# A change to a kernel

A Trainium2 kernel in Tile for eight cores. Each change is traced through the code before it is run; then its result is given, and at the end why.

## The inputs

From the reference program:

~~~python
kernel_name = 'mk_adaln_d1_jaxref_r8_784c1a'
~~~

The reference program's inputs, by name, type and shape, before any split over the cores:

~~~text
L0_attn_x: bfloat16 [4, 512, 128]
L0_attn_Wq: bfloat16 [128, 128]
L0_attn_Wk: bfloat16 [128, 128]
L0_attn_Wv: bfloat16 [128, 128]
L0_attn_Wg: bfloat16 [128, 128]
L0_attn_Wo: bfloat16 [128, 128]
L0_attn_gn_w: bfloat16 [128]
L0_attn_gn_b: bfloat16 [128]
L0_ffn_W1: bfloat16 [8, 128, 256]
L0_ffn_b1: bfloat16 [8, 256]
L0_ffn_W3: bfloat16 [8, 128, 256]
L0_ffn_b3: bfloat16 [8, 256]
L0_ffn_W2: bfloat16 [8, 256, 128]
L0_ffn_b2: bfloat16 [8, 128]
L0_ffn_Wg: bfloat16 [128, 8]
L0_ffn_bg: bfloat16 [8]
L0_ffn_Wf: bfloat16 [128, 128]
L0_ffn_bf: bfloat16 [128]
L0_c: bfloat16 [4, 128]
L0_wmod: bfloat16 [128, 768]
~~~

## The kernel

This version passes the check below.

~~~python
import numpy as np
import ml_dtypes
from concourse import bass, mybir
from concourse.libnrt import PhysicalAddress, get_dma_mask_from_physical, logical_to_physical_core_id
F32 = mybir.dt.float32
BF16 = mybir.dt.bfloat16
ALU = mybir.AluOpType
ACTF = mybir.ActivationFunctionType
PSUM = bass.MemoryType.PSUM
_BD = ("core_a", "core_b")
def input_shard_spec():
    return {
        "L0_attn_x": (_BD, None, None),
        "L0_c": (_BD, None),
    }
def _tables():
    bf = ml_dtypes.bfloat16
    P = np.arange(128)
    head = P // 8
    d = P % 8
    ident = np.eye(128)
    perm = np.zeros((128, 128))
    for h in range(16):
        for i in range(4):
            perm[h * 8 + i + 4, h * 8 + i] = -1.0
            perm[h * 8 + i, h * 8 + i + 4] = 1.0
    same = (head[:, None] == head[None, :]).astype(np.float64)
    b8 = same / 8.0
    cent = ident - b8
    mean = np.full((128, 128), 1.0 / 128.0)
    causal = (P[:, None] % 32 <= np.arange(32)[None, :]).astype(np.float64)
    smask = (((P % 32) // 8)[:, None] == np.arange(4)[None, :]).astype(np.float64)
    con1 = np.concatenate([ident, perm, cent], axis=1)
    con2 = np.concatenate(
        [np.repeat(smask, 32, axis=1), ident - mean, mean, b8] + [causal] * 8 + [same, same], axis=1
    )
    inv = 1.0 / 10000.0 ** (np.arange(0, 8, 2) / 8.0)
    f = inv[d % 4]
    gam = 1.0 - 2.0 ** (-5.0 - head)
    lg = np.log(gam)
    def tab(t, sign, scale):
        ang = t[None, :] * f[:, None]
        w = np.exp(sign * t[None, :] * lg[:, None]) * scale
        return np.stack([np.cos(ang) * w, np.sin(ang) * w], axis=1)
    t = np.arange(256, dtype=np.float64)
    q = tab(t, 1.0, 8 ** -0.5)
    k = tab(t, -1.0, 1.0)
    rope = np.stack([k, q], axis=1).reshape(128, 1024)
    dyn = np.zeros((2, 128, 768))
    dyn[0, :, 0:128] = ident
    dyn[1, :, 128:256] = ident
    pk = tab(t - 256.0, -1.0, 1.0)
    dyn[1, :, 256:] = pk.transpose(2, 1, 0).reshape(128, 512)
    return con1.astype(bf), con2.astype(bf), rope.astype(bf), dyn.reshape(256, 768).astype(bf)
def kernel(tc, ins, outs):
    nc = tc.nc
    con1_np, con2_np, rope_np, dyn_np = _tables()
    con1_d = nc.inline_tensor(con1_np, name="kcon1")
    con2_d = nc.inline_tensor(con2_np, name="kcon2")
    rope_d = nc.inline_tensor(rope_np, name="krope")
    dyn_d = nc.inline_tensor(dyn_np, name="kdyn")
    with tc.tile_pool(name="wp", bufs=1) as wp, tc.tile_pool(name="pp", bufs=1, space=PSUM) as pp:
        def sb(shape, dt, name, tag=None, bufs=None):
            if tag is None:
                return wp.tile(shape, dt, name=name)
            return wp.tile(shape, dt, name=name, tag=tag, bufs=bufs)
        def bank(i, name, shape=(128, 512)):
            return pp.tile(list(shape), F32, name=name, tag="bank%d" % i)
        V, S, G, T = nc.vector, nc.scalar, nc.gpsimd, nc.tensor
        mm = T.matmul
        with tc.manual_schedule():
            x = sb([128, 2, 2, 128], BF16, "x")
            cT = sb([128, 1], BF16, "cT")
            con1 = sb([128, 384], BF16, "con1")
            wmod = sb([128, 768], BF16, "wmod")
            wk = sb([128, 128], BF16, "wk")
            wq = sb([128, 128], BF16, "wq")
            dyn = sb([128, 768], BF16, "dyn")
            rope = sb([128, 2, 2, 256], BF16, "rope")
            wv = sb([128, 128], BF16, "wv")
            wg = sb([128, 128], BF16, "wg")
            con2 = sb([128, 1024], BF16, "con2")
            ld = nc.sync.dma_start
            ld(out=x[:], in_=ins["L0_attn_x"][0].rearrange("(k p j) d -> p k j d", k=2, j=2))
            ld(out=cT[:], in_=ins["L0_c"].rearrange("o d -> d o"))
            ld(out=con1[:], in_=con1_d[:, :])
            ld(out=wv[:], in_=ins["L0_attn_Wv"][:, :])
            ld(out=rope[:].rearrange("p a b c -> p (a b c)"), in_=rope_d[:, :])
            ld(out=con2[:], in_=con2_d[:, :])
            half = S.partition_id() % 2
            S.dma_start(out=dyn[:], in_=dyn_d[bass.ds(half * 128, 128), :])
            S.preload_act_table_set("natural_log_exp_and_others")
            G.dma_start(out=wmod[:], in_=ins["L0_wmod"][:, :])
            G.dma_start(out=wk[:], in_=ins["L0_attn_Wk"][:, :])
            G.dma_start(out=wg[:], in_=ins["L0_attn_Wg"][:, :])
            G.dma_start(out=wq[:], in_=ins["L0_attn_Wq"][:, :])
            ident, perm, cent = con1[:, 0:128], con1[:, 128:256], con1[:, 256:384]
            sel = [dyn[:, 0:128], dyn[:, 128:256]]
            smask = con2[:, 0:128].rearrange("p (s j) -> p s j", s=4)
            cen2, mean2, b8 = con2[:, 128:256], con2[:, 256:384], con2[:, 384:512]
            emask = con2[:, 512:1024]
            same = con2[:, 768:896]
            wo = sb([128, 128], BF16, "wo")
            gnw = sb([128, 1], BF16, "gnw")
            gnb = sb([128, 1], BF16, "gnb")
            fg = sb([128, 8], BF16, "fg")
            b1 = sb([128, 8, 2], BF16, "b1")
            b3 = sb([8, 256], BF16, "b3")
            bgz = sb([128, 8], BF16, "bgz")
            bf = sb([1, 128], BF16, "bf")
            bfz = sb([128, 128], BF16, "bfz")
            b2 = sb([8, 128], BF16, "b2")
            w1 = sb([128, 8, 256], BF16, "w1")
            w3 = sb([128, 8, 256], BF16, "w3")
            w2 = sb([128, 8, 2, 128], BF16, "w2")
            wf = sb([128, 128], BF16, "wf")
            epsc = sb([128, 1], F32, "epsc")
            onec = sb([128, 1], F32, "onec")
            ones = sb([128, 256], BF16, "ones")
            vblk = sb([128, 8, 4, 4, 8], BF16, "vblk")
            V.memset(ones[:], 1.0)
            V.memset(epsc[:], 1e-5)
            V.memset(onec[:], 1.0)
            V.memset(bgz[:], 0.0)
            V.memset(bfz[:], 0.0)
            V.memset(vblk[:], 0.0)
            near = sb([128, 3, 256], BF16, "near")
            far = sb([128, 4, 256], BF16, "far")
            V.memset(near[:], 0.0)
            V.memset(far[:], 0.0)
            b3z = sb([128, 256], BF16, "b3z")
            b1z = sb([128, 256], BF16, "b1z")
            b1r = sb([2, 256], BF16, "b1r")
            G.memset(b1z[:], 0.0)
            sbz = sb([128, 15], BF16, "sbz")
            G.memset(b3z[:], 0.0)
            G.memset(sbz[:], 0.0)
            ld(out=wo[:], in_=ins["L0_attn_Wo"][:, :])
            ld(out=gnb[:], in_=ins["L0_attn_gn_b"].rearrange("(d o) -> d o", o=1))
            ld(out=gnw[:], in_=ins["L0_attn_gn_w"].rearrange("(d o) -> d o", o=1))
            ld(out=wf[:], in_=ins["L0_ffn_Wf"][:, :])
            ld(out=w3[:], in_=ins["L0_ffn_W3"].rearrange("e d h -> d e h"))
            ld(out=w1[:], in_=ins["L0_ffn_W1"].rearrange("e d h -> d e h"))
            ld(out=b3[:], in_=ins["L0_ffn_b3"][:, :])
            ld(out=b1r[:], in_=ins["L0_ffn_b1"][0:2, :])
            ld(out=b1[:], in_=ins["L0_ffn_b1"].rearrange("e (p b) -> p e b", b=2))
            ld(out=fg[:], in_=ins["L0_ffn_Wg"][:, :])
            ld(out=bgz[0:1, :], in_=ins["L0_ffn_bg"].rearrange("(o e) -> o e", o=1))
            ld(out=bf[:], in_=ins["L0_ffn_bf"].rearrange("(o d) -> o d", o=1))
            ld(out=w2[:], in_=ins["L0_ffn_W2"].rearrange("e (p b) o -> p e b o", b=2))
            ld(out=b2[:], in_=ins["L0_ffn_b2"][:, :])
            dum = [bank(2, "dum")]
            def keep_warm(n):
                for _ in range(n):
                    mm(dum[0][:, 0:256], ones[:, 0:128], ones[:], start=True, stop=True, skip_group_check=True)
            keep_warm(14)
            cc = sb([128, 1], F32, "cc")
            ce = sb([128, 3], F32, "ce")
            scf = sb([128, 1], F32, "scf")
            sc = sb([128, 2], BF16, "sc")
            st = sb([128, 4, 6], F32, "st")
            mv = sb([128, 4, 2], F32, "mv")
            x4 = x[:].rearrange("p k j d -> p (k j) d")
            V.tensor_scalar(cc[:], cT[:], -80.0, None, ALU.max)
            S.activation(ce[:, 0:1], cc[:], ACTF.Exp, scale=-1.0)
            lnv = sb([128, 4], F32, "lnv")
            rs = sb([128, 4], F32, "rs")
            def rstd(k):
                S.activation(lnv[:, k::2], mv[:, k::2, 1], ACTF.Ln, bias=epsc[:])
                return lambda: S.activation(rs[:, k::2], lnv[:, k::2], ACTF.Exp, scale=-0.5)
            xn = sb([128, 2, 2, 128], BF16, "xn")
            xn4 = xn[:].rearrange("p k j d -> p (k j) d")
            def norm(t):
                V.tensor_scalar(
                    xn4[:, t, :], x4[:, t, :], mv[:, t, 0:1], rs[:, t:t + 1], ALU.subtract, ALU.mult
                )
            V.bn_stats(st[:, 0, :], x4[:, 0, :])
            V.bn_stats(st[:, 2, :], x4[:, 2, :])
            V.bn_aggr(mv[:, 0, :], st[:, 0, :])
            V.bn_aggr(mv[:, 2, :], st[:, 2, :])
            S.activation(ce[:, 1:2], ce[:, 0:1], ACTF.Ln, bias=onec[:])
            exp02 = rstd(0)
            S.activation(ce[:, 2:3], ce[:, 1:2], ACTF.Exp, scale=-1.0)
            exp02()
            V.bn_stats(st[:, 1, :], x4[:, 1, :])
            V.bn_stats(st[:, 3, :], x4[:, 3, :])
            V.bn_aggr(mv[:, 1, :], st[:, 1, :])
            V.bn_aggr(mv[:, 3, :], st[:, 3, :])
            exp13 = rstd(1)
            exp13()
            V.tensor_tensor(sc[:, 0:1], cc[:], ce[:, 2:3], ALU.mult)
            V.tensor_tensor(scf[:], cc[:], ce[:, 2:3], ALU.mult)
            norm(0)
            norm(2)
            V.tensor_tensor(sc[:, 1:2], scf[:], sc[:, 0:1], ALU.subtract)
            norm(1)
            norm(3)
            pw1 = bank(1, "pw1")
            mm(pw1[:, 0:256], wk[:], con1[:, 0:256], start=True, stop=True)
            keep_warm(2)
            kqT = sb([128, 2, 2, 128], BF16, "kqT")
            pmod = bank(0, "pmod")
            for i, j in enumerate((0, 1, 3, 4)):
                mm(pmod[:, i:i + 1], wmod[:, j * 128:(j + 1) * 128], sc[:, 0:1], start=True, stop=(j not in (1, 4)))
                if j in (1, 4):
                    mm(pmod[:, i:i + 1], ident, ones[:, 0:1], start=False, stop=True)
            mod = sb([128, 4], F32, "mod")
            S.copy(mod[:], pmod[:, 0:4])
            pw2 = bank(7, "pw2")
            vgT = sb([128, 2, 128], BF16, "vgT")
            gabs = sb([128, 129], F32, "gabs")
            gsgn = sb([128, 129], F32, "gsgn")
            gr = sb([128, 129], F32, "gr")
            pxt = [bank(3, "pxt0"), bank(5, "pxt1")]
            pxp = bank(6, "pxp")
            hm = sb([128, 256], BF16, "hm")
            hp = sb([128, 2, 128], BF16, "hp")
            for j in range(2):
                for k in range(2):
                    mm(pxt[j][:, 0:128], xn[:, k, j, :], sel[k], start=(k == 0), stop=(k == 1))
            for j in range(2):
                mm(pxp[:, 128 * j:128 + 128 * j], xn[:, 0, j, :], ident, start=True, stop=True)
            pmg = bank(0, "pmg")
            for k in range(2):
                mm(pmg[:, 0:1], wmod[:, 256:384], sc[:, k:k + 1], start=(k == 0), stop=(k == 1))
            for k in range(2):
                mm(
                    pmg[:, 1:129], sc[:, k:k + 1].to_broadcast([128, 128]), wmod[:, 640:768],
                    start=(k == 0), stop=(k == 1),
                )
            pw1q = bank(2, "pw1q")
            mm(pw1q[:, 0:256], wq[:], con1[:, 0:256], start=True, stop=True)
            mm(pw2[:, 0:128], wv[:], cent, start=True, stop=True)
            mm(pw2[:, 128:256], wg[:], ident, start=True, stop=True)
            S.activation(hm[:, 0::2], pxt[0][:, 0:128], ACTF.Identity, bias=mod[:, 0:1], scale=mod[:, 1:2])
            S.copy(kqT[:, 0].rearrange("p r d -> p (r d)"), pw1[:, 0:256])
            V.tensor_scalar(hm[:, 1::2], pxt[1][:, 0:128], mod[:, 1:2], mod[:, 0:1], ALU.mult, ALU.add)
            S.activation(gabs[:], pmg[:, 0:129], ACTF.Abs, scale=2.0)
            S.copy(kqT[:, 1].rearrange("p r d -> p (r d)"), pw1q[:, 0:256])
            S.copy(vgT[:].rearrange("p a d -> p (a d)"), pw2[:, 0:256])
            S.activation(
                hp[:].rearrange("p j k -> p (j k)"), pxp[:, 0:256], ACTF.Identity,
                bias=mod[:, 0:1], scale=mod[:, 1:2],
            )
            V.tensor_scalar(gsgn[:], pmg[:, 0:129], 0.0, 0.5, ALU.is_ge, ALU.subtract)
            G.tensor_copy(sbz[:, 7:8], mod[:, 2:3])
            xc = sb([128, 4, 128], BF16, "xc")
            for t in range(4):
                G.tensor_scalar(xc[:, t, :], x4[:, t, :], mv[:, t, 0:1], None, ALU.subtract)
            pk = bank(4, "pk")
            pq = bank(5, "pq")
            pgt = bank(3, "pgt")
            gcl = sb([128, 256], F32, "gcl")
            for r in range(2):
                mm(pk[:, r * 256:r * 256 + 256], kqT[:, 0, r, :], hm[:], start=True, stop=True)
            for r in range(2):
                mm(pq[:, r * 256:r * 256 + 256], kqT[:, 1, r, :], hm[:], start=True, stop=True)
            pvr = bank(1, "pvr")
            mm(pgt[:, 0:256], vgT[:, 1, :], hm[:], start=True, stop=True)
            graw = sb([128, 256], F32, "graw")
            S.copy(graw[:], pgt[:, 0:256])
            wvs = vgT[:, 0, :].rearrange("p (g s e) -> p g s e", g=4, s=4)
            for c in range(8):
                for s in range(4):
                    mm(
                        pvr[32 * s:32 * s + 32, 32 * c:32 * c + 32], hm[:, 32 * c:32 * c + 32], wvs[:, :, s, :],
                        start=True, stop=True,
                    )
            pkp = bank(6, "pkp")
            for j in range(2):
                mm(
                    pkp[:, j * 256:j * 256 + 256], hp[:, j, :], kqT[:, 0].rearrange("p r d -> p (r d)"),
                    start=True, stop=True,
                )
            pv = bank(7, "pv")
            for j in range(2):
                mm(pv[:, 256 + j * 128:384 + j * 128], hp[:, j, :], vgT[:, 0, :], start=True, stop=True)
            for t in range(2):
                mm(pv[:, t * 128:t * 128 + 128], hm[:, t * 128:t * 128 + 128], vgT[:, 0, :], start=True, stop=True)
            km = sb([128, 2, 256], BF16, "km")
            kr = sb([128, 256], BF16, "kr")
            kz = sb([128, 8, 4, 32], BF16, "kz")
            qm = sb([128, 2, 256], BF16, "qm")
            qr = sb([128, 256], BF16, "qr")
            V.tensor_tensor(km[:].rearrange("p a b -> p (a b)"), pk[:], rope[:, 0].rearrange("p a b -> p (a b)"), ALU.mult)
            V.tensor_tensor(qm[:].rearrange("p a b -> p (a b)"), pq[:], rope[:, 1].rearrange("p a b -> p (a b)"), ALU.mult)
            V.tensor_tensor(kr[:], km[:, 0, :], km[:, 1, :], ALU.add)
            G.tensor_tensor(qr[:], qm[:, 0, :], qm[:, 1, :], ALU.add)
            V.tensor_tensor(
                kz[:],
                kr[:].rearrange("p (c j) -> p c j", c=8).unsqueeze(2).to_broadcast([128, 8, 4, 32]),
                smask.unsqueeze(1).to_broadcast([128, 8, 4, 32]),
                ALU.mult,
            )
            kp = sb([128, 2, 2, 128], BF16, "kp")
            V.tensor_tensor(kp[:].rearrange("p j r d -> p (j r d)"), pkp[:], dyn[:, 256:768], ALU.mult)
            V.scalar_tensor_tensor(gr[:], gabs[:], 0.5, gsgn[:], ALU.max, ALU.mult)
            vt = sb([128, 4, 128], BF16, "vt")
            sg = sb([128, 256], F32, "sg")
            kt = sb([128, 2, 128], BF16, "kt")
            def vcopy(s):
                r = slice(32 * s, 32 * s + 32)
                S.copy(vblk[r, :, :, s, :], pvr[r, 0:256].rearrange("p (c g e) -> p c g e", c=8, g=4))
            vcopy(0)
            vcopy(1)
            S.copy(vt[:].rearrange("p t d -> p (t d)"), pv[:])
            pkt = pp.tile([128, 2, 128], BF16, name="pkt", tag="bank0")
            for t in range(2):
                T.transpose(pkt[:, t, :], kr[:, t * 128:(t + 1) * 128], ident)
            S.copy(kt[:], pkt[:])
            vcopy(2)
            vcopy(3)
            gate = sb([128, 256], F32, "gate")
            gnbf = sb([128, 1], F32, "gnbf")
            gbz = sb([128, 256], BF16, "gbz")
            b1f = sb([128, 8, 2], F32, "b1f")
            G.tensor_copy(gnbf[:], gnb[:])
            G.tensor_scalar(gcl[:], graw[:], -80.0, None, ALU.max)
            w1v = w1[:].rearrange("p e (h b) -> p e b h", b=2)
            w3v = w3[:].rearrange("p e (h b) -> p e b h", b=2)
            pb = bank(2, "pb")
            def shift3(e):
                mm(
                    pb[0:8, 0:256], sbz[:, 7 - e:15 - e], w3[:, e, :],
                    start=(e == 0), stop=(e == 7), skip_group_check=True,
                )
            psc = [bank(i, "psc%d" % g) for g, i in enumerate((3, 4, 5, 7))]
            for c in range(8):
                for g in range(4):
                    r = slice(32 * g, 32 * g + 32)
                    cs = slice(32 * c, 32 * c + 32)
                    mm(psc[g][:, cs], kz[r, c].rearrange("p s j -> p (s j)"), qr[r, cs], start=True, stop=True)
            for t in range(2):
                for g in range(4):
                    r = slice(32 * g, 32 * g + 32)
                    if t == 1 and g == 3:
                        continue
                    mm(psc[g][:, 256 + t * 128:384 + t * 128], kt[r, t, :], vt[r, t, :], start=True, stop=True)
            pst = bank(0, "pst")
            n = 0
            for j in range(2):
                for r in range(2):
                    mm(pst[:, 0:128], kp[:, j, r, :], vt[:, 2 + j, :], start=(n == 0), stop=(n == 3))
                    n += 1
            woL = sb([128, 2, 128], BF16, "woL")
            for e in range(4):
                shift3(e)
            at = sb([128, 4, 512], BF16, "at")
            sts = sb([128, 128], BF16, "sts")
            ats3 = sb([128, 384], BF16, "ats3")
            ats2 = sb([128, 512], BF16, "ats2")
            V.tensor_tensor(at[:, 0, :], psc[0][:], emask, ALU.mult)
            S.copy(ats3[:], psc[3][:, 0:384])
            G.tensor_tensor(at[:, 3, 0:384], ats3[:], emask[:, 0:384], ALU.mult)
            wog = sb([128, 128], BF16, "wog")
            G.tensor_scalar(wog[:], wo[:], gr[:, 0:1], None, ALU.mult)
            S.copy(ats2[:], psc[2][:])
            S.activation(sg[:], gcl[:], ACTF.Exp, scale=-1.0)
            S.activation(sg[:], sg[:], ACTF.Ln, bias=onec[:])
            S.activation(sg[:], sg[:], ACTF.Exp, scale=-1.0)
            V.tensor_tensor(at[:, 1, :], psc[1][:], emask, ALU.mult)
            V.tensor_tensor(at[:, 2, :], ats2[:], emask, ALU.mult)
            V.tensor_tensor(sts[:], pst[:, 0:128], same, ALU.mult)
            V.tensor_tensor(gate[:], gcl[:], sg[:], ALU.mult)
            wfg = sb([128, 128], BF16, "wfg")
            G.tensor_tensor(wfg[:], wf[:], gr[:, 1:129], ALU.mult)
            G.tensor_tensor(bfz[0:1, :], bf[:], gr[0:1, 1:129], ALU.mult)
            G.tensor_scalar(gbz[:], gate[:], gnbf[:], None, ALU.mult)
            pob = bank(6, "po")
            po = pob[:, 0:256]
            for n, gs in enumerate(((0, 1), (3, 2))):
                for g in gs:
                    for t in range(2):
                        lo = t * 128 + g * 32 + 32
                        if lo < 256:
                            mm(
                                po[:, lo:256], at[:, g, 256 + t * 128:384 + t * 128], qr[:, lo:256],
                                start=(g == 0 and t == 0), stop=False, skip_group_check=True,
                            )
                if n == 1:
                    mm(po, sts[:], qr[:], start=False, stop=False, skip_group_check=True)
                for c in range(8):
                    cs = slice(32 * c, 32 * c + 32)
                    for g in gs:
                        mm(
                            po[32 * g:32 * g + 32, cs], vblk[:, c, g].rearrange("p s e -> p (s e)"), at[:, g, cs],
                            start=False, stop=(n == 1), skip_group_check=True,
                        )
            pwo = bank(1, "pwo")
            mm(pwo[:, 0:128], wog[:], ident, start=True, stop=True)
            mm(pwo[:, 128:256], wog[:], cen2, start=True, stop=True)
            sq = sb([128, 256], BF16, "sq")
            S.activation(sq[:], po, ACTF.Square)
            S.copy(woL[:].rearrange("p a d -> p (a d)"), pwo[:, 0:256])
            az = sb([128, 256], BF16, "az")
            V.scalar_tensor_tensor(az[:], po, gnw[:], gate[:], ALU.mult, ALU.mult)
            for e in range(4, 8):
                shift3(e)
            pfb = bank(7, "pf")
            pf = pfb[:, 0:256].rearrange("p (j d) -> p j d", j=2)
            for j in range(2):
                for k in range(2):
                    mm(pf[:, j, :], sel[k], x[:, k, j, :], start=(j == 0 and k == 0), stop=False, skip_group_check=True)
                mm(pf[:, j, :], ones[:, 0:128], bfz[:], start=False, stop=False, skip_group_check=True)
            pvar = bank(0, "pvar")
            mm(pvar[:, 0:256], b8, sq[:], start=True, stop=True)
            pwf = bank(5, "pwf")
            w2T = sb([128, 4, 128], BF16, "w2T")
            w2g = sb([128, 2, 2, 128], BF16, "w2g")
            for i in range(4):
                mm(pwf[:, i * 128:i * 128 + 128], w2[:, 6 + i // 2, i % 2, :], ident, start=True, stop=True)
            for e in range(2):
                mm(
                    pb[0:2, 256:512], sbz[:, 7 - e:9 - e], w1[:, e, :],
                    start=False, stop=(e == 1), skip_group_check=True,
                )
            lv = sb([128, 256], F32, "lv")
            rz = sb([128, 256], BF16, "rz")
            S.activation(lv[:], pvar[:, 0:256], ACTF.Ln, bias=epsc[:])
            S.activation(rz[:], lv[:], ACTF.Exp, scale=-0.5)
            z = sb([128, 256], BF16, "z")
            V.tensor_tensor(z[:], az[:], rz[:], ALU.mult)
            V.tensor_tensor(b3z[0:8, :], pb[0:8, 0:256], b3[:], ALU.add)
            V.tensor_tensor(b1z[0:2, :], pb[0:2, 256:512], b1r[:], ALU.add)
            pxc = bank(1, "pxc")
            xcv = pxc[:, 0:256].rearrange("d (p j) -> d j p", j=2)
            for j in range(2):
                for k in range(2):
                    mm(
                        xcv[:, j, :], xc[:, 2 * k + j, :], sel[k],
                        start=(j == 0 and k == 0), stop=False, skip_group_check=True,
                    )
            mm(pxc[:, 0:256], woL[:, 1, :], gbz[:], start=False, stop=False, skip_group_check=True)
            S.copy(w2T[:].rearrange("p i h -> p (i h)"), pwf[:])
            mm(pxc[:, 0:256], woL[:, 1, :], z[:], start=False, stop=True, skip_group_check=True)
            pwg = bank(5, "pwg")
            for i in range(4):
                mm(pwg[:, i * 128:i * 128 + 128], w2T[:, i, :], wfg[:], start=True, stop=True)
            for j in range(2):
                mm(pf[:, j, :], gbz[:, j::2], woL[:, 0, :], start=False, stop=False, skip_group_check=True)
                mm(pf[:, j, :], z[:, j::2], woL[:, 0, :], start=False, stop=False, skip_group_check=True)
            sq2 = sb([128, 256], BF16, "sq2")
            S.activation(sq2[:], pxc[:, 0:256], ACTF.Square)
            ax = sb([128, 256], BF16, "ax")
            V.tensor_scalar(ax[:], pxc[:, 0:256], mod[:, 3:4], None, ALU.mult)
            V.tensor_copy(w2g[:].rearrange("p e b d -> p (e b d)"), pwg[:])
            pv2 = bank(6, "pv2")
            mm(pv2[:, 0:256], mean2, sq2[:], start=True, stop=True)
            b1v = b1z[:].rearrange("p (h b) -> p b h", b=2)
            b3v = b3z[:].rearrange("p (h b) -> p b h", b=2)
            p1s, p3s, h3s, us, hss = {}, {}, {}, {}, {}
            def bias3(e):
                p3 = p3s[e] = bank(3 + 2 * (e % 2), "p3")
                for b in range(2):
                    mm(
                        p3[:, b * 256:b * 256 + 256], b3v[:, b, :], ident[:, e:e + 1].to_broadcast([128, 256]),
                        start=(b == 0), stop=False, skip_group_check=True,
                    )
            def bias1(e):
                p1 = p1s[e] = bank(4 + 2 * (e % 2), "p1")
                for b in range(2):
                    mm(
                        p1[:, b * 256:b * 256 + 256], b1v[:, b, :], ident[:, e:e + 1].to_broadcast([128, 256]),
                        start=(b == 0), stop=False, skip_group_check=True,
                    )
            bias3(0)
            bias1(0)
            for e in range(2, 8):
                for b in range(2):
                    i = 252 + 2 * e + b
                    mm(
                        pxc[:, i:i + 1], w1v[:, e, b, :], sbz[:, 7:8],
                        start=False, stop=True, skip_group_check=True,
                    )
            l2 = sb([128, 256], F32, "l2")
            r2 = sb([128, 256], BF16, "r2")
            S.activation(l2[:], pv2[:, 0:256], ACTF.Ln, bias=epsc[:])
            S.activation(r2[:], l2[:], ACTF.Exp, scale=-0.5)
            S.preload_act_table_set("silu_and_others")
            h2 = sb([128, 256], BF16, "h2")
            V.tensor_tensor(h2[:], ax[:], r2[:], ALU.mult)
            bias3(1)
            bias1(1)
            V.tensor_tensor(
                b1f[:, 2:8].rearrange("p e b -> p (e b)"), pxc[:, 256:268],
                b1[:, 2:8].rearrange("p e b -> p (e b)"), ALU.add,
            )
            pmx = bank(0, "pmx")
            def up3(e):
                for b in range(2):
                    mm(
                        p3s[e][:, b * 256:b * 256 + 256], w3v[:, e, b, :], h2[:],
                        start=False, stop=(b == 1), skip_group_check=True,
                    )
            def up1(e):
                pre = e < 2
                if not pre:
                    p1s[e] = bank(4 + 2 * (e % 2), "p1")
                for b in range(2):
                    mm(
                        p1s[e][:, b * 256:b * 256 + 256], w1v[:, e, b, :], h2[:],
                        start=not pre, stop=True, skip_group_check=True,
                    )
            def h3copy(e, eng=None):
                h3 = h3s[e] = sb([128, 2, 256], BF16, "h3", tag="h3", bufs=3)
                (eng or S.copy)(h3[:].rearrange("p b k -> p (b k)"), p3s[e][:])
            def umul(e, bs=(0, 1)):
                if 0 in bs:
                    us[e] = sb([128, 2, 256], BF16, "u", tag="u", bufs=3)
                if e < 2:
                    V.tensor_tensor(
                        us[e][:].rearrange("p b k -> p (b k)"), p1s[e][:], h3s[e][:].rearrange("p b k -> p (b k)"),
                        ALU.mult,
                    )
                    return
                for b in bs:
                    sl = slice(b * 256, b * 256 + 256)
                    V.scalar_tensor_tensor(
                        us[e][:, b, :], p1s[e][:, sl], b1f[:, e, b:b + 1], h3s[e][:, b, :], ALU.add, ALU.mult
                    )
            def act(e, bs=None):
                if bs is None or bs == 0:
                    hss[e] = sb([128, 2, 256], BF16, "hs", tag="hs", bufs=3)
                if bs is None:
                    S.activation(hss[e][:], us[e][:], ACTF.Silu)
                else:
                    S.activation(hss[e][:, bs, :], us[e][:, bs, :], ACTF.Silu)
            ess, pes = {}, {}
            def down(e):
                if e % 2 == 0:
                    pes[e // 2] = bank(1 + (e // 2) % 2, "pe")
                pe = pes[e // 2][:].rearrange("p (e j d) -> p e j d", e=2, j=2)
                for j in range(2):
                    for b in range(2):
                        mm(pe[:, e % 2, j, :], hss[e][:, b, j::2], w2[:, e, b, :], start=(b == 0), stop=(b == 1))
            def evac(i, eng, part=None):
                if not part:
                    ess[i] = sb([128, 2, 2, 128], BF16, "es", tag="es", bufs=3)
                o = ess[i][:].rearrange("p e j d -> p (e j d)")
                sl = slice(0, 512) if part is None else slice(part * 256, part * 256 + 256)
                eng(o[:, sl], pes[i][:, sl])
            dgs = {}
            def diag(i):
                dg = dgs[i] = sb([128, 2, 2, 128], BF16, "dg", tag="dg", bufs=3)
                for j in range(2):
                    G.tensor_tensor(
                        dg[:, :, j, :],
                        wgt[:, j, 2 * i:2 * i + 2].unsqueeze(2).to_broadcast([128, 2, 128]),
                        ident.unsqueeze(1).to_broadcast([128, 2, 128]),
                        ALU.mult,
                    )
            def mix(i):
                for e in range(2):
                    for j in range(2):
                        mm(
                            pmx[:, j * 128:j * 128 + 128], ess[i][:, e, j, :], dgs[i][:, e, j, :],
                            start=False, stop=(i == 2 and e == 1), skip_group_check=True,
                        )
            hws = {}
            def scale(e, b, eng):
                if b == 0:
                    hws[e] = sb([128, 2, 256], BF16, "hw%d" % e)
                eng.tensor_tensor(hws[e][:, b, :], hss[e][:, b, :], wb[:, e - 6, :], ALU.mult)
            def last(e, bs=(0, 1)):
                for b in bs:
                    for j in range(2):
                        mm(
                            pf[:, j, :], hws[e][:, b, j::2], w2g[:, e - 6, b, :],
                            start=False, stop=(e == 7 and b == 1), skip_group_check=True,
                        )
            mx = sb([128, 2, 8], F32, "mx")
            dl = sb([128, 2, 8], F32, "dl")
            keep = sb([128, 2, 8], F32, "keep")
            th = sb([128, 2, 8], F32, "th")
            den = sb([128, 2, 8], F32, "den")
            ee = sb([128, 2, 8], F32, "ee")
            ssum = sb([128, 2], F32, "ssum")
            wgt = sb([128, 2, 8], BF16, "wgt")
            wT = sb([8, 256], BF16, "wT")
            pwt = pmx[0:8, 0:256]
            wb = sb([128, 2, 256], BF16, "wb")
            pwb = [
                bk[:, 256:512].rearrange("h (p j) -> h j p", j=2) for bk in (pmx, pfb)
            ]
            up3(0)
            up1(0)
            up3(1)
            up1(1)
            plb = bank(2, "pl")
            pl = plb[:, 0:16].rearrange("p (j e) -> p j e", j=2)
            for j in range(2):
                mm(pl[:, j, :], h2[:, j::2], fg[:], start=(j == 0), stop=False, skip_group_check=True)
                mm(
                    pl[:, j, :], sbz[:, 7:8].to_broadcast([128, 128]), fg[:],
                    start=False, stop=False, skip_group_check=True,
                )
                mm(pl[:, j, :], ones[:, 0:128], bgz[:], start=False, stop=True, skip_group_check=True)
            h3copy(0, V.tensor_copy)
            h3copy(1)
            umul(0)
            bias3(2)
            up3(2)
            umul(1)
            up1(2)
            act(0)
            bias3(3)
            up3(3)
            for j in range(2):
                V.max(mx[:, j, :], pl[:, j, :])
            V.tensor_tensor(dl[:], pl, mx[:, :, 0:1].to_broadcast([128, 2, 8]), ALU.subtract)
            V.tensor_tensor(keep[:], pl, mx[:, :, 1:2].to_broadcast([128, 2, 8]), ALU.is_ge)
            h3copy(2)
            S.activation(th[:], dl[:], ACTF.Tanh, scale=0.5)
            G.tensor_scalar(den[:], th[:], -1.0, 1.0, ALU.mult, ALU.add)
            G.tensor_scalar(th[:], th[:], 1.0, None, ALU.add)
            act(1)
            down(0)
            up1(3)
            umul(2, (0,))
            V.reciprocal(den[:], den[:])
            umul(2, (1,))
            G.tensor_tensor(ee[:], th[:], den[:], ALU.mult)
            G.tensor_tensor(keep[:], ee[:], keep[:], ALU.mult)
            bias3(4)
            up3(4)
            h3copy(3)
            act(2)
            down(1)
            up1(4)
            umul(3, (0,))
            V.reduce_sum(ssum[:], ee[:], axis=mybir.AxisListType.X)
            umul(3, (1,))
            V.reciprocal(ssum[:], ssum[:])
            for j in range(2):
                G.tensor_scalar(wgt[:, j, :], keep[:, j, :], ssum[:, j:j + 1], None, ALU.mult)
            evac(0, V.tensor_copy)
            for i in range(3):
                diag(i)
            bias3(5)
            up3(5)
            h3copy(4)
            act(3)
            down(2)
            up1(5)
            umul(4)
            for j in range(2):
                mm(pwt[:, j * 128:j * 128 + 128], wgt[:, j, :], ident, start=(j == 0), stop=True, skip_group_check=True)
            for e in range(2):
                for j in range(2):
                    mm(
                        pwb[e][:, j, :], wgt[:, j, 6 + e:7 + e].to_broadcast([128, 128]), ident,
                        start=False, stop=True, skip_group_check=True,
                    )
            bias3(6)
            up3(6)
            h3copy(5)
            act(4)
            down(3)
            up1(6)
            umul(5)
            S.copy(wb[:, 1, :], pfb[:, 256:512])
            evac(1, V.tensor_copy)
            bias3(7)
            up3(7)
            h3copy(6)
            S.copy(wT[:], pwt)
            act(5)
            down(4)
            up1(7)
            umul(6)
            S.copy(wb[:, 0, :], pmx[:, 256:512])
            h3copy(7)
            evac(2, V.tensor_copy, 0)
            act(6)
            down(5)
            umul(7)
            mm(pmx[:, 0:256], b2[:], wT[:], start=True, stop=False, skip_group_check=True)
            mix(0)
            mix(1)
            evac(2, V.tensor_copy, 1)
            scale(6, 0, G)
            act(7, 0)
            act(7, 1)
            mix(2)
            scale(6, 1, V)
            scale(7, 0, V)
            scale(7, 1, V)
            mxs = sb([128, 256], BF16, "mxs")
            yo = sb([128, 256], BF16, "yo")
            S.copy(mxs[:], pmx[:, 0:256])
            last(6)
            last(7, (0,))
            for j in range(2):
                mm(pf[:, j, :], mxs[:, j * 128:j * 128 + 128], wfg[:], start=False, stop=False, skip_group_check=True)
            last(7, (1,))
            S.copy(yo[:], pfb[:, 0:256])
        ov = outs[0].rearrange("b (h p j) d -> p (b h) (j d)", h=2, j=2)
        nc.sync.dma_start(out=ov[:, 0, :], in_=yo[:])
        with tc.collective(replica_groups=[list(range(8))], shared_outs=[near[:], far[:]], sems=2) as cc_:
            def route(arm, rank):
                phys = [
                    logical_to_physical_core_id(arm.logical - arm.logical % 8 + r, arm.node_id_4, trn_type="TRN2")
                    for r in (rank, 0)
                ]
                return phys[1], get_dma_mask_from_physical(*phys)
            for arm in tc.SwitchCoreId([mybir.EngineType.Pool], n=256):
                rank = arm.logical % 8
                if rank == 0:
                    cc_.wait_entry_barrier(synchronizes=[near[:], far[:]])
                    for sem, dst, ranks in ((0, near, range(1, 4)), (1, far, range(4, 8))):
                        total = sum(route(arm, r)[1].bit_count() for r in ranks)
                        cc_.wait_inc(cc_.sems[sem], total, acquire=[dst[:]])
                else:
                    phys, mask = route(arm, rank)
                    pa = PhysicalAddress.from_phys(phys)
                    dst, slot, sem = (near, rank - 1, 0) if rank < 4 else (far, rank - 4, 1)
                    cc_.remote_dma(
                        dst[:, slot, :], yo[:], remote_sem=cc_.sems[sem], pid=pa.pnc, routing_id=pa.rid,
                        dma_engine_mask=mask,
                    )
        nc.sync.dma_start(out=ov[:, 1:4, :], in_=near[:])
        nc.scalar.dma_start(out=ov[:, 4:8, :], in_=far[:])
~~~

## The check

Each version is built for the chip and then run in the instruction-level simulator with its race detector on. The run must end, and the outputs must be finite and agree with the reference within bounds. A version can fail by a data race, a semaphore race, a deadlock, NaN or inf, wrong values, a read of memory that it has not written, or a refusal by the build. The simulator fills memory that was never written with NaN and refuses most reads of bytes that still belong to an earlier tile. Tile gives a tile its slot at its first write; tiles of one tag take their slots in the order in which the code first writes them, while other ready work may be reordered; a deadlock over slots is found when the kernel is built. The race detector takes semaphore waits and drains, with what follows from them, as order. Queue order serves between TensorE's matmuls and transposes, except in the row-tile case below; on another engine it does not order a compute instruction's write after an earlier compute instruction's read, whatever the distance. It also counts as data races, when nothing orders them, two engines on one PSUM bank and 32-partition quadrant, reads included; two matmuls from different row tiles of one tiling mode into one bank and quadrant; and two Pool instructions in which different Q7 cores both read or both write the same 16 partitions, the cores being counted from each operand's start partition. A wait on an engine's compute instruction covers its earlier compute instructions. Most reads of SBUF or PSUM bytes last written under another tensor's name are refused, padding included.

## Change 1, to the kernel above

~~~diff
--- before.py
+++ after.py
@@ -104,7 +104,6 @@
             gnw = sb([128, 1], BF16, "gnw")
             gnb = sb([128, 1], BF16, "gnb")
             fg = sb([128, 8], BF16, "fg")
-            b1 = sb([128, 8, 2], BF16, "b1")
             b3 = sb([8, 256], BF16, "b3")
             bgz = sb([128, 8], BF16, "bgz")
             bf = sb([1, 128], BF16, "bf")
@@ -128,12 +127,9 @@
             far = sb([128, 4, 256], BF16, "far")
             V.memset(near[:], 0.0)
             V.memset(far[:], 0.0)
-            b3z = sb([128, 256], BF16, "b3z")
-            b1z = sb([128, 256], BF16, "b1z")
-            b1r = sb([2, 256], BF16, "b1r")
-            G.memset(b1z[:], 0.0)
-            sbz = sb([128, 15], BF16, "sbz")
-            G.memset(b3z[:], 0.0)
+            b1 = sb([8, 256], BF16, "b1")
+            bz = sb([128, 128], BF16, "bz")
+            sbz = sb([128, 39], BF16, "sbz")
             G.memset(sbz[:], 0.0)
             ld(out=wo[:], in_=ins["L0_attn_Wo"][:, :])
             ld(out=gnb[:], in_=ins["L0_attn_gn_b"].rearrange("(d o) -> d o", o=1))
@@ -142,8 +138,7 @@
             ld(out=w3[:], in_=ins["L0_ffn_W3"].rearrange("e d h -> d e h"))
             ld(out=w1[:], in_=ins["L0_ffn_W1"].rearrange("e d h -> d e h"))
             ld(out=b3[:], in_=ins["L0_ffn_b3"][:, :])
-            ld(out=b1r[:], in_=ins["L0_ffn_b1"][0:2, :])
-            ld(out=b1[:], in_=ins["L0_ffn_b1"].rearrange("e (p b) -> p e b", b=2))
+            ld(out=b1[:], in_=ins["L0_ffn_b1"][:, :])
             ld(out=fg[:], in_=ins["L0_ffn_Wg"][:, :])
             ld(out=bgz[0:1, :], in_=ins["L0_ffn_bg"].rearrange("(o e) -> o e", o=1))
             ld(out=bf[:], in_=ins["L0_ffn_bf"].rearrange("(o d) -> o d", o=1))
@@ -313,17 +308,19 @@
             gate = sb([128, 256], F32, "gate")
             gnbf = sb([128, 1], F32, "gnbf")
             gbz = sb([128, 256], BF16, "gbz")
-            b1f = sb([128, 8, 2], F32, "b1f")
             G.tensor_copy(gnbf[:], gnb[:])
             G.tensor_scalar(gcl[:], graw[:], -80.0, None, ALU.max)
             w1v = w1[:].rearrange("p e (h b) -> p e b h", b=2)
             w3v = w3[:].rearrange("p e (h b) -> p e b h", b=2)
             pb = bank(2, "pb")
-            def shift3(e):
-                mm(
-                    pb[0:8, 0:256], sbz[:, 7 - e:15 - e], w3[:, e, :],
-                    start=(e == 0), stop=(e == 7), skip_group_check=True,
-                )
+            def shift(e):
+                for b in range(2):
+                    for i, wv_ in enumerate((w3v, w1v)):
+                        g = 2 * i + b
+                        mm(
+                            pb[32 * g:32 * g + 32, 0:128], sbz[:, 7 - e:39 - e], wv_[:, e, b, :],
+                            start=(e == 0), stop=False, skip_group_check=True,
+                        )
             psc = [bank(i, "psc%d" % g) for g, i in enumerate((3, 4, 5, 7))]
             for c in range(8):
                 for g in range(4):
@@ -344,7 +341,7 @@
                     n += 1
             woL = sb([128, 2, 128], BF16, "woL")
             for e in range(4):
-                shift3(e)
+                shift(e)
             at = sb([128, 4, 512], BF16, "at")
             sts = sb([128, 128], BF16, "sts")
             ats3 = sb([128, 384], BF16, "ats3")
@@ -394,8 +391,6 @@
             S.copy(woL[:].rearrange("p a d -> p (a d)"), pwo[:, 0:256])
             az = sb([128, 256], BF16, "az")
             V.scalar_tensor_tensor(az[:], po, gnw[:], gate[:], ALU.mult, ALU.mult)
-            for e in range(4, 8):
-                shift3(e)
             pfb = bank(7, "pf")
             pf = pfb[:, 0:256].rearrange("p (j d) -> p j d", j=2)
             for j in range(2):
@@ -409,19 +404,22 @@
             w2g = sb([128, 2, 2, 128], BF16, "w2g")
             for i in range(4):
                 mm(pwf[:, i * 128:i * 128 + 128], w2[:, 6 + i // 2, i % 2, :], ident, start=True, stop=True)
-            for e in range(2):
-                mm(
-                    pb[0:2, 256:512], sbz[:, 7 - e:9 - e], w1[:, e, :],
-                    start=False, stop=(e == 1), skip_group_check=True,
-                )
+            for e in range(4, 8):
+                shift(e)
+            for b in range(2):
+                for i, bt in enumerate((b3, b1)):
+                    g = 2 * i + b
+                    mm(
+                        pb[32 * g:32 * g + 32, 0:128], ident[0:8, 0:32], bt[:, b::2],
+                        start=False, stop=True, skip_group_check=True,
+                    )
             lv = sb([128, 256], F32, "lv")
             rz = sb([128, 256], BF16, "rz")
             S.activation(lv[:], pvar[:, 0:256], ACTF.Ln, bias=epsc[:])
             S.activation(rz[:], lv[:], ACTF.Exp, scale=-0.5)
             z = sb([128, 256], BF16, "z")
             V.tensor_tensor(z[:], az[:], rz[:], ALU.mult)
-            V.tensor_tensor(b3z[0:8, :], pb[0:8, 0:256], b3[:], ALU.add)
-            V.tensor_tensor(b1z[0:2, :], pb[0:2, 256:512], b1r[:], ALU.add)
+            V.tensor_copy(bz[:], pb[:, 0:128])
             pxc = bank(1, "pxc")
             xcv = pxc[:, 0:256].rearrange("d (p j) -> d j p", j=2)
             for j in range(2):
@@ -446,32 +444,22 @@
             V.tensor_copy(w2g[:].rearrange("p e b d -> p (e b d)"), pwg[:])
             pv2 = bank(6, "pv2")
             mm(pv2[:, 0:256], mean2, sq2[:], start=True, stop=True)
-            b1v = b1z[:].rearrange("p (h b) -> p b h", b=2)
-            b3v = b3z[:].rearrange("p (h b) -> p b h", b=2)
             p1s, p3s, h3s, us, hss = {}, {}, {}, {}, {}
-            def bias3(e):
-                p3 = p3s[e] = bank(3 + 2 * (e % 2), "p3")
+            def bias(e3, e1):
+                if e3 is not None:
+                    p3s[e3] = bank(3 + 2 * (e3 % 2), "p3")
+                if e1 is not None:
+                    p1s[e1] = bank(4 + 2 * (e1 % 2), "p1")
                 for b in range(2):
-                    mm(
-                        p3[:, b * 256:b * 256 + 256], b3v[:, b, :], ident[:, e:e + 1].to_broadcast([128, 256]),
-                        start=(b == 0), stop=False, skip_group_check=True,
-                    )
-            def bias1(e):
-                p1 = p1s[e] = bank(4 + 2 * (e % 2), "p1")
-                for b in range(2):
-                    mm(
-                        p1[:, b * 256:b * 256 + 256], b1v[:, b, :], ident[:, e:e + 1].to_broadcast([128, 256]),
-                        start=(b == 0), stop=False, skip_group_check=True,
-                    )
-            bias3(0)
-            bias1(0)
-            for e in range(2, 8):
-                for b in range(2):
-                    i = 252 + 2 * e + b
-                    mm(
-                        pxc[:, i:i + 1], w1v[:, e, b, :], sbz[:, 7:8],
-                        start=False, stop=True, skip_group_check=True,
-                    )
+                    for e, ps, g in ((e3, p3s, b), (e1, p1s, 2 + b)):
+                        if e is not None:
+                            r = slice(32 * g, 32 * g + 32)
+                            mm(
+                                ps[e][:, b * 256:b * 256 + 256], bz[r, :],
+                                ident[r, 32 * g + e:32 * g + e + 1].to_broadcast([32, 256]),
+                                start=True, stop=False, skip_group_check=True,
+                            )
+            bias(0, 0)
             l2 = sb([128, 256], F32, "l2")
             r2 = sb([128, 256], BF16, "r2")
             S.activation(l2[:], pv2[:, 0:256], ACTF.Ln, bias=epsc[:])
@@ -479,12 +467,7 @@
             S.preload_act_table_set("silu_and_others")
             h2 = sb([128, 256], BF16, "h2")
             V.tensor_tensor(h2[:], ax[:], r2[:], ALU.mult)
-            bias3(1)
-            bias1(1)
-            V.tensor_tensor(
-                b1f[:, 2:8].rearrange("p e b -> p (e b)"), pxc[:, 256:268],
-                b1[:, 2:8].rearrange("p e b -> p (e b)"), ALU.add,
-            )
+            bias(1, 1)
             pmx = bank(0, "pmx")
             def up3(e):
                 for b in range(2):
@@ -493,31 +476,20 @@
                         start=False, stop=(b == 1), skip_group_check=True,
                     )
             def up1(e):
-                pre = e < 2
-                if not pre:
-                    p1s[e] = bank(4 + 2 * (e % 2), "p1")
                 for b in range(2):
                     mm(
                         p1s[e][:, b * 256:b * 256 + 256], w1v[:, e, b, :], h2[:],
-                        start=not pre, stop=True, skip_group_check=True,
+                        start=False, stop=True, skip_group_check=True,
                     )
             def h3copy(e, eng=None):
                 h3 = h3s[e] = sb([128, 2, 256], BF16, "h3", tag="h3", bufs=3)
                 (eng or S.copy)(h3[:].rearrange("p b k -> p (b k)"), p3s[e][:])
-            def umul(e, bs=(0, 1)):
-                if 0 in bs:
-                    us[e] = sb([128, 2, 256], BF16, "u", tag="u", bufs=3)
-                if e < 2:
-                    V.tensor_tensor(
-                        us[e][:].rearrange("p b k -> p (b k)"), p1s[e][:], h3s[e][:].rearrange("p b k -> p (b k)"),
-                        ALU.mult,
-                    )
-                    return
-                for b in bs:
-                    sl = slice(b * 256, b * 256 + 256)
-                    V.scalar_tensor_tensor(
-                        us[e][:, b, :], p1s[e][:, sl], b1f[:, e, b:b + 1], h3s[e][:, b, :], ALU.add, ALU.mult
-                    )
+            def umul(e):
+                us[e] = sb([128, 2, 256], BF16, "u", tag="u", bufs=3)
+                V.tensor_tensor(
+                    us[e][:].rearrange("p b k -> p (b k)"), p1s[e][:], h3s[e][:].rearrange("p b k -> p (b k)"),
+                    ALU.mult,
+                )
             def act(e, bs=None):
                 if bs is None or bs == 0:
                     hss[e] = sb([128, 2, 256], BF16, "hs", tag="hs", bufs=3)
@@ -598,13 +570,13 @@
             h3copy(0, V.tensor_copy)
             h3copy(1)
             umul(0)
-            bias3(2)
+            bias(2, None)
             up3(2)
             umul(1)
+            bias(3, 2)
             up1(2)
+            up3(3)
             act(0)
-            bias3(3)
-            up3(3)
             for j in range(2):
                 V.max(mx[:, j, :], pl[:, j, :])
             V.tensor_tensor(dl[:], pl, mx[:, :, 0:1].to_broadcast([128, 2, 8]), ALU.subtract)
@@ -614,35 +586,35 @@
             G.tensor_scalar(den[:], th[:], -1.0, 1.0, ALU.mult, ALU.add)
             G.tensor_scalar(th[:], th[:], 1.0, None, ALU.add)
             act(1)
+            bias(4, 3)
             down(0)
             up1(3)
-            umul(2, (0,))
+            umul(2)
             V.reciprocal(den[:], den[:])
-            umul(2, (1,))
             G.tensor_tensor(ee[:], th[:], den[:], ALU.mult)
             G.tensor_tensor(keep[:], ee[:], keep[:], ALU.mult)
-            bias3(4)
             up3(4)
             h3copy(3)
             act(2)
+            bias(5, 4)
             down(1)
             up1(4)
-            umul(3, (0,))
+            umul(3)
             V.reduce_sum(ssum[:], ee[:], axis=mybir.AxisListType.X)
-            umul(3, (1,))
             V.reciprocal(ssum[:], ssum[:])
             for j in range(2):
                 G.tensor_scalar(wgt[:, j, :], keep[:, j, :], ssum[:, j:j + 1], None, ALU.mult)
             evac(0, V.tensor_copy)
             for i in range(3):
                 diag(i)
-            bias3(5)
             up3(5)
             h3copy(4)
             act(3)
+            bias(6, 5)
             down(2)
             up1(5)
             umul(4)
+            up3(6)
             for j in range(2):
                 mm(pwt[:, j * 128:j * 128 + 128], wgt[:, j, :], ident, start=(j == 0), stop=True, skip_group_check=True)
             for e in range(2):
@@ -651,25 +623,24 @@
                         pwb[e][:, j, :], wgt[:, j, 6 + e:7 + e].to_broadcast([128, 128]), ident,
                         start=False, stop=True, skip_group_check=True,
                     )
-            bias3(6)
-            up3(6)
             h3copy(5)
             act(4)
+            bias(7, 6)
             down(3)
             up1(6)
             umul(5)
-            S.copy(wb[:, 1, :], pfb[:, 256:512])
             evac(1, V.tensor_copy)
-            bias3(7)
             up3(7)
             h3copy(6)
-            S.copy(wT[:], pwt)
+            S.copy(wb[:, 1, :], pfb[:, 256:512])
             act(5)
+            bias(None, 7)
             down(4)
             up1(7)
             umul(6)
+            h3copy(7)
+            S.copy(wT[:], pwt)
             S.copy(wb[:, 0, :], pmx[:, 256:512])
-            h3copy(7)
             evac(2, V.tensor_copy, 0)
             act(6)
             down(5)
@@ -677,7 +648,7 @@
             mm(pmx[:, 0:256], b2[:], wT[:], start=True, stop=False, skip_group_check=True)
             mix(0)
             mix(1)
-            evac(2, V.tensor_copy, 1)
+            evac(2, S.copy, 1)
             scale(6, 0, G)
             act(7, 0)
             act(7, 1)
~~~

### Trace

1. The diff, hunk by hunk.
   - `b1` changes from [128, 8, 2] to [8, 256]. `b1r`, `b1z` and `b3z` go, with two Pool memsets. `bz` [128, 128] BF16 is new, and `sbz` widens from 15 to 39 columns.
   - The loads: one `b1` load replaces `b1r` and the strided `b1`.
   - `b1f` goes. `shift3` becomes `shift(e)`: four matmuls into `pb[32g:32g+32, 0:128]` in bank 2.
   - The `shift` calls for e = 4..7 move after the `pwf` matmuls. Four K = 8 matmuls then add `b3` and `b1`.
   - One `V.tensor_copy(bz[:], pb[:, 0:128])` replaces two adds.
   - `bias3`/`bias1` become `bias(e3, e1)`, with `bz[r, :]` as stationary operand and banks 3/5 and 4/6 as outputs. The `pxc[:, 256:268]` matmuls and the `b1f` add go.
   - `up1` always uses `start=False`. `umul` becomes one `tensor_tensor` for every e.
   - The main loop is re-ordered with `bias(2, None)`, `bias(3, 2)` up to `bias(None, 7)`. `up3`, `h3copy` and the `wb`/`wT` copies move, and the last `evac` part goes to ScalarE.

2. The window into `sbz`. The value sits in column 7, from `G.tensor_copy(sbz[:, 7:8], mod[:, 2:3])`; the rest is zero from `G.memset(sbz[:], 0.0)`. For e = 0 the window is 7:39, with the value in output row 0. For e = 4 it is 3:35, row 4. For e = 7 it is 0:32, row 7. Each has 32 columns, within 39, so output row 32g+e receives shift·W and every other row gets zero added.

3. The written bits in `pb`. For e = 0 each of the four matmuls has `start=True` and writes its own quadrant g. The Trainium skill's PSUM page says a start clears the bank over the written quadrants only, so the four groups do not clear each other. Later trips have `start=False` and accumulate. All have K = 128, hence different column tiles and one row span, which is not a row-tile conflict.

4. The K = 8 additions: `ident[0:8, 0:32]` gives [8, 32] against `bt[:, b::2]` = [8, 128], output [32, 128]. The shapes agree and both operands start at partition 0. Rows 8..31 receive zeros. All four use row tile 0, so no second row tile of that mode reaches bank 2.

5. Is every row of `bz` written before a read? `V.tensor_copy(bz[:], pb[:, 0:128])` covers 128 partitions, and all four quadrants of `pb` were written in steps 3 and 4. The source is PSUM and the destination SBUF, legal for VectorE. Layout: rows 0..7 hold W3 with b = 0, rows 32..39 W3 with b = 1, rows 64..71 W1 with b = 0, rows 96..103 W1 with b = 1.

6. `bias(0, 0)` by hand. It opens `p3s[0]` in bank 3 and `p1s[0]` in bank 4, then issues:
   - b = 0, g = 0: `bz[0:32]`, bank 3, columns 0:256, all 128 partitions.
   - b = 0, g = 2: `bz[64:96]`, bank 4, columns 0:256.
   - b = 1, g = 1: `bz[32:64]`, bank 3, columns 256:512.
   - b = 1, g = 3: `bz[96:128]`, bank 4, columns 256:512.
   
   The selector `ident[r, 32 * g + e : ...]` is one only at row 32g+e, so the selected row is right.

7. Does anything order the two writes into bank 3? Their operands start at partitions 0 and 32 with K = 32, so they are row tiles 0 and 1 of one tiling mode. Both write M = 128, hence all four quadrants of bank 3. Between them stands only a matmul from row tile 2 into another bank; both are on TensorE and no semaphore wait separates them. The Trainium skill's PSUM page says different row tiles may not access one bank at the same time, that software must synchronise them, and that such a pair raises a collision. Tile gives two TensorE instructions queue order only, and the check does not accept that across row tiles. Disjoint columns do not help, since the unit is bank and quadrant. Bank 4 has the same conflict between row tiles 2 and 3. `bias(2, None)` issues row tiles 0 and 1 into bank 3 back to back. By contrast the `psc[g]` matmuls in the unchanged code keep one row tile per bank.

8. The written bits in the same loop. The removed code had `start=(b == 0)`; the new line has `start=True` for both b. In bank 3 the b = 1 matmul clears the bits of the whole bank over all quadrants, those of columns 0:256 included. Then `up3(0)` writes columns 0:256 with `start=False`, finds clear bits and overwrites. The bias of half b = 0 is lost for every expert, in both p3 and p1. That gives finite but shifted values, even in strict queue order.

9. The bank rotation. `bias(4, 3)` takes bank 3 after `h3copy(2)` and bank 6 after `umul(1)`. `bias(5, 4)` takes bank 5 after `h3copy(3)` and bank 4 after `umul(2)`. `bias(7, 6)` follows `h3copy(5)` and `umul(4)`; `bias(None, 7)` follows `umul(5)`. Every earlier reader is written before the next tile, so no slot cycle appears.

10. `evac(2, S.copy, 1)` reads bank 1 after `down(5)`, in a bank whose other half VectorE read earlier. Tile serialises two engines on one bank of a tensor, which covers that pair. The dropped `b1f` and `b1z` have no remaining reader in the printed lines.

11. Weighing. The build has no evident objection: shapes, dtypes and operand memories are legal. Two faults stand. The row-tile pairs in banks 3 and 4 are unordered writes to one bank and quadrant, present at the first `bias(0, 0)`. The second `start=True` drops half of each bias, but that shows only when outputs are compared. The forecast is a data race at the bias matmuls, with wrong values behind it.

Verdict before the run: it fails with a data race (chance of passing: 4 in 100).

### Result

The version failed with a data race.

~~~text
concourse.bass_interp.WorkerRaceCondition: Worker process crashed during simulation: 1 (exit code 1), 2 (exit code 1), 3 (exit code 1), 4 (exit code 1), 5 (exit code 1), 6 (exit code 1), 7 (exit code 1), 8 (exit code 1)
Worker 1 raised bass_rust.PsumBankConflict: PSUM bank conflict (core 0): PE WRITE(p3_556) and the earlier PE WRITE(p3_556) both use PSUM bank 4, partitions 0-31, and nothing orders them: the earlier instruction is PE instruction #458 and engine PE is only synchronized with PE instructions through #438. PSUM collision: two Tensor Engine matmuls from different row tiles (stationary operands at SBUF partitions 0 and 32, tiling mode 32x128) write the same PSUM bank quadrant (partitions 0-127 and 0-127) without ordering. The PE array runs different row tiles of one tiling mode concurrently; on trn2 [cut]
Prior Instruction I-558 :  PE Matmult out=[dt.float32@p3_556_set:[[512, 128], [1, 256]]] in=[dt.bfloat16@con1_104_set:[[384, 32], [0, 256]], dt.bfloat16@bz_155_set:[[128, 32], [1, 128]]] start_tensor_calc=True stop_tensor_calc=False tile_size=(32, 128) tile_position=(0, 0) ldweights=False  layer=timed_kernel
Current Instruction I-560 :  PE Matmult out=[dt.float32@p3_556_set+256:[[512, 128], [1, 256]]] in=[dt.bfloat16@con1_104_set+12320:[[384, 32], [0, 256]], dt.bfloat16@bz_155_set+4096:[[128, 32], [1, 128]]] start_tensor_calc=True stop_tensor_calc=False tile_size=(32, 128) tile_position=(32, 0) ldweights=False  layer=timed_kernel
Prior Instruction Traceback:
File "kernel.py", line 462, in kernel
bias(0, 0)
File "kernel.py", line 457, in bias
mm(
~~~

## Trying a fix

Step 7 found it: I-558 and I-560 are its b = 0 and b = 1 writes of `p3s[0]` (`p3_556`), row tiles at partitions 0 and 32, mode 32x128; physical bank 4 carries tag `bank3`. Contracting all 128 rows removes the tiles. Step 8's second start needs mending too.

~~~diff
--- before.py
+++ after.py
@@ -454,9 +454,8 @@
                     for e, ps, g in ((e3, p3s, b), (e1, p1s, 2 + b)):
                         if e is not None:
-                            r = slice(32 * g, 32 * g + 32)
                             mm(
-                                ps[e][:, b * 256:b * 256 + 256], bz[r, :],
-                                ident[r, 32 * g + e:32 * g + e + 1].to_broadcast([32, 256]),
-                                start=True, stop=False, skip_group_check=True,
+                                ps[e][:, b * 256:b * 256 + 256], bz[:],
+                                ident[:, 32 * g + e:32 * g + e + 1].to_broadcast([128, 256]),
+                                start=(b == 0), stop=False, skip_group_check=True,
                             )
             bias(0, 0)
~~~

With K = 128 no bias matmul has a row tile, and column 32g+e of `ident` still picks one row of the fully written `bz`. One start per bank leaves the b = 0 bits set, so `up3` and `up1` accumulate. The bank and buffer rotations follow earlier readers in code order. The remaining risks are the quadrant starts in `pb`, the K = 8 additions, and the BF16 rounding of every `b1`; none looks fatal. Chance of passing: 88 in 100.

The patched version passed the check.

The pass confirms that full-height bias matmuls, with `start=(b == 0)`, build, run free of a reported race and give values within bounds; the patched version was not run on a chip. The patch cures the fault without a wait. It gives up the 32-row tiling of the bias matmuls, and so the overlap of different row tiles in different banks, but keeps the packed `bz`. The new start condition was not tested alone.

## Why change 1 failed

The Trainium skill's PSUM page gives the deciding rule: two TensorE writes from different row tiles of one tiling mode may not meet unordered in one bank and quadrant, and it is up to software to order them. Before the change, `b3z` and `b1z` were read over all 128 partitions, so queue order served, and `start=(b == 0)` kept the first half's written bits.

A run on the chip would be harmed: the same page reports an error at four or more fp32 columns per matmul between row tiles, and these matmuls write 256.

The trace in hindsight. Step 7 decided it, and its claim that disjoint columns do not excuse the pair holds.

Step 8 was not settled by a run. The second `start=True`, after which `up3(0)` overwrites columns 0:256, follows from the code and the written-bit rule, but the failing version reached no output, and the patched version changed both lines at once.

For steps 2 to 5, the patched version ran with the same `sbz` windows, quadrant starts and K = 8 additions, and its values were within bounds. For step 9, the failing version reached the simulator, so the build found no deadlock over slots; the patched version ran through the rotation to the end.

To carry over. When a change feeds matmuls from 32-partition slices of a stationary operand, list for each PSUM bank the start partitions of every matmul that writes it: two different ones of one tiling mode that write the same quadrant need an order between them that rests on a semaphore wait or a drain, even for disjoint columns, or have to go to different banks, or to become one row tile or one full-height contraction. Check separately that, where several column groups of a bank and quadrant are open at once, begun and still to be accumulated into, only the first matmul there has `start=True`.
